# A change to a kernel

A Trainium2 kernel in raw Bass. Each change is traced through the code before it is run; then its result is given, and at the end why.

## The inputs

From the reference program:

~~~python
kernel_name = 'mk_adj_preln_d1_adj_r2_957e18'
_drawn_inputs = setup_inputs
def setup_inputs(seed: int=0):
    np.random.seed(seed)
    _w = jnp.asarray
    def _rec_inputs():
        import jax
        import jax.numpy as jnp
        _gk = jax.random.key(seed)
        x = -0.0002928 + 1 * jax.random.normal(jax.random.fold_in(_gk, 1), (16, 512, 256), jnp.float32)
        _a = jax.random.bernoulli(jax.random.fold_in(_gk, 2), 0.015625, (512, 512))
        _af = _a.astype(jnp.float32)
        adj = _af
        return (x, adj)
    x, adj = _rec_inputs()
    def _L0_gnn_setup():
        import jax, jax.numpy as jnp
        import numpy as np
        B, N, D, H = (4, 1024, 256, 8)
        HD = D // H
        key = jax.random.key(seed)
        ks = jax.random.split(key, 10)
        x = jax.random.normal(ks[0], (B, N, D), dtype=jnp.float32)
        adj = (jax.random.uniform(ks[1], (N, N)) < 0.1).astype(jnp.float32)
        s = 1.0 / np.sqrt(D)
        Wq = jax.random.normal(ks[2], (D, D), dtype=jnp.float32) * s
        Wk = jax.random.normal(ks[3], (D, D), dtype=jnp.float32) * s
        Wv = jax.random.normal(ks[4], (D, D), dtype=jnp.float32) * s
        Wo = jax.random.normal(ks[5], (D, D), dtype=jnp.float32) * s
        bq = jnp.zeros((D,), jnp.float32)
        bk = jnp.zeros((D,), jnp.float32)
        bv = jnp.zeros((D,), jnp.float32)
        bo = jnp.zeros((D,), jnp.float32)
        return {'x': x, 'adj': adj, 'Wq': Wq, 'bq': bq, 'Wk': Wk, 'bk': bk, 'Wv': Wv, 'bv': bv, 'Wo': Wo, 'bo': bo}
    _L0_gnn_all = _L0_gnn_setup()
    _L0_gnn_in = {k: v for k, v in _L0_gnn_all.items() if k in ('Wq', 'bq', 'Wk', 'bk', 'Wv', 'bv', 'Wo', 'bo')}
    del _L0_gnn_all
    return {'x': x, 'adj': adj, 'L0_gnn_Wq': _L0_gnn_in['Wq'], 'L0_gnn_bq': _L0_gnn_in['bq'], 'L0_gnn_Wk': _L0_gnn_in['Wk'], 'L0_gnn_bk': _L0_gnn_in['bk'], 'L0_gnn_Wv': _L0_gnn_in['Wv'], 'L0_gnn_bv': _L0_gnn_in['bv'], 'L0_gnn_Wo': _L0_gnn_in['Wo'], 'L0_gnn_bo': _L0_gnn_in['bo']}
def setup_inputs(seed=0):
    import zlib
    import numpy as np
    out = dict(_drawn_inputs(seed))
    spreads = {'L0_gnn_bq': (0.0, 0.724),
     'L0_gnn_bk': (0.0, 0.8),
     'L0_gnn_bv': (0.0, 0.1),
     'L0_gnn_bo': (0.0, 0.1)}
    factors = {}
    for name, (base, spread) in spreads.items():
        noise = np.random.default_rng([zlib.crc32(name.encode()), seed]).standard_normal(out[name].shape)
        drawn = base * np.exp(spread * noise) if base else spread * noise
        out[name] = jnp.asarray(drawn.astype(out[name].dtype))
    for name, factor in factors.items():
        out[name] = (out[name] * factor).astype(out[name].dtype)
    return out
~~~

## The kernel

This version passes the check below. Parts that the changes do not touch are left out, as marked.

~~~python
import math
from contextlib import ExitStack
import concourse.bass as bass
from concourse import mybir
HEADS = 8
EPS = 1e-5
MASKED = 1e9
MASK_UNIT = 625.0
MASK_SCALE = -1600000.0
def gnn_attention(nc, x, adj, Wq, bq, Wk, bk, Wv, bv, Wo, bo, out):
    fp32 = mybir.dt.float32
    fp32r = mybir.dt.float32r
    ALU = mybir.AluOpType
    ACT = mybir.ActivationFunctionType
    B, N, D = x.shape
    P = 128
    HD = D // HEADS
    TT = N // P
    DT = D // P
    G = P // HD
    GROUPS = DT * B
    SCALE = 1.0 / math.sqrt(HD)
    MROW = 3 * HD
    KROWS = MROW + 2
    assert N == 512 and D == 256 and G == 4 and TT == 4 and DT == 2
    SLOTS = 2 * TT
    MAX_AHEAD = 6
    PV_BEHIND = 2
    FIRST_SLOT = -9
    LAST_SLOT = SLOTS * B + 2
    JOBS = ("v0", "q1", "k1", "o0", "v1", "o1", "q0", "k0")
    JOB_OF = (1, 1, 1, -1, 1, -1, 2, 2)
    FIRST_JOBS = {-8: ("q0", 0), -7: ("k0", 0), -6: ("q1", 0), -5: ("k1", 0), -4: ("v0", 0), -3: ("v1", 0), -2: (None, 0),
                  -1: (None, 0), 0: ("q0", 1), 1: ("k0", 1), 2: ("q1", 1), 3: ("k1", 1), 5: ("v0", 1)}
    BIAS_SLOT = -2
    H_AT = 3
    SUMS_BEHIND = 5
    SCALAR_SOON = (1, 4, 5, 6)
    SCALAR_FOURTH = (1, 5)
    SCALAR_SECOND = (1, 2, 3, 4, 5, 6, 7)
    VECTOR_FIRST = (2, 3, 7)
    WARM_UP = 68
    KEEP_WARM = 10
    STEPS = 8
    x_tiles = x.rearrange("b (t p) d -> b p t d", p=P)
    out_tiles = out.rearrange("b (t p) d -> b p t d", p=P)
    ctx = ExitStack()
    with ctx:
        def sb(name, shape, dt=fp32):
            return ctx.enter_context(nc.sbuf_tensor(name, shape, dt))
        def sem(name):
            return ctx.enter_context(nc.semaphore(name))
        ident = sb("ident", [P, P])
        mask_diag = sb("mask_diag", [P, P], fp32r)
        ones = sb("ones", [P, HD])
        adj_raw = sb("adj_raw", [P, TT, N])
        mask = sb("mask", [P, TT, N])
# ... lines 58 to 65 left out
        x_in = [sb(f"x_in{i}", [P, TT, D]) for i in range(2)]
# ... lines 67 to 74 left out
        rstd = sb("rstd", [P, TT])
        mean_rstd = sb("mean_rstd", [P, TT])
        shift = sb("shift", [P, TT])
        normed = sb("normed", [P, TT, D])
        hT_hi = [sb(f"hT_hi{i}", [P, DT, N], fp32r) for i in range(2)]
        hT_lo = [sb(f"hT_lo{i}", [P, DT, N], fp32r) for i in range(2)]
# ... lines 81 to 85 left out
        masked_out = [sb(f"masked_out{i}", [P, N]) for i in range(2)]
        row_max = [sb(f"row_max{g}", [P, G, TT]) for g in range(DT)]
        max_rows = [sb(f"max_rows{g}", [G * TT, 2, P], fp32r) for g in range(DT)]
        probsT = [sb(f"probsT{k}", [P, G, N]) for k in range(TT)]
        sums = [sb(f"sums{g}", [P, G, N]) for g in range(DT)]
        sum_cols = sb("sum_cols", [P, N // HD, HD])
        inv_cols = sb("inv_cols", [P, N // HD])
        inv_sum = sb("inv_sum", [P, N // HD, HD])
        attnT = [[sb(f"attnT{i}{g}", [P, N]) for g in range(DT)] for i in range(2)]
        y = sb("y", [P, TT, D])
        def bank(name):
            return ctx.enter_context(nc.psum_tensor(name, [P, N], fp32))
        ps_max = [bank(f"ps_max{j}") for j in range(G)]
        ps_prob = [bank(f"ps_prob{i}") for i in range(2)]
        ps_attn = bank("ps_attn")
        ps_job = bank("ps_job")
        last_bank = (ps_job, ps_max[1], ps_max[2], ps_max[0])
        loaded = {n: sem(f"loaded_{n}") for n in ("Wq", "Wk", "Wv", "Wo", "bqk", "bv", "bo", "adj")}
        ident_ready = sem("ident_ready")
# ... lines 105 to 119 left out
        res_loaded = sem("res_loaded")
        stats_ready = sem("stats_ready")
        mean_var_ready = sem("mean_var_ready")
        rs_step = sem("rs_step")
        normed_ready = sem("normed_ready")
        res_ready = sem("res_ready")
        h_done = [sem(f"h_done{d}") for d in range(DT)]
# ... lines 127 to 130 left out
        job_taken = {j: sem(f"job_taken_{j}") for j in JOBS}
# ... lines 132 to 141 left out
        probs_ready = sem("probs_ready")
        added = sem("added")
        attn_done = sem("attn_done")
        sums_done = sem("sums_done")
# ... lines 146 to 150 left out
        last_taken = sem("last_taken")
        stored = sem("stored")
        def wait(eng, s, value):
            if value > 0:
                eng.wait_ge(s, value)
        def has(b):
            return 0 <= b < B
        def has_group(n):
            return 0 <= n < GROUPS
        def job_at(s):
            if s in FIRST_JOBS:
                return FIRST_JOBS[s]
            b, f = divmod(s, SLOTS)
            j = JOBS[f]
            b += JOB_OF[f]
            if s < 0 or not has(b) or (j[0] == "o" and b == B - 1):
                return None, 0
            return j, b
        def job_bank(s):
            return ps_attn if s < 0 and s % 2 else ps_job
        def job_before(s):
            for at in range(s - 1, FIRST_SLOT - 1, -1):
                j, b = job_at(at)
                if j and job_bank(at) is job_bank(s):
                    return j, b
            return None, 0
        def bank_of(q):
            s, j = divmod(q, G)
            return ps_max[0] if j == 2 else ps_prob[(3 * s + min(j, 2)) % 2]
        def bank_user(q):
            s, j = divmod(q, G)
            if j == 2:
                return q - G
            s, i = divmod(3 * s + min(j, 2) - 2, 3)
            return s * G + (0, 1, 3)[i]
        def by_matrix(q):
            s, j = divmod(q, G)
            return ((j == 1 and s % SLOTS not in SCALAR_SECOND) or (j == 3 and s % SLOTS not in SCALAR_FOURTH) or q < 2
                    or s >= SLOTS * B - MAX_AHEAD)
        def by_vector(q):
            return not by_matrix(q) and q % G == 0 and q // G % SLOTS in VECTOR_FIRST
        def seeds(q):
            return sum(not by_matrix(i) and by_vector(i) == by_vector(q) for i in range(q + 1))
        def group_summed(s):
            n, k = divmod(s - SUMS_BEHIND, TT)
            return n if k == 0 and has_group(n) else None
        def halves_h(s):
            if s == FIRST_SLOT:
                return [(0, d) for d in range(DT)]
            if s in (-1, 5):
                return [(1 + (s > 0), d) for d in range(DT)]
            b, d = s // SLOTS + 2, s % SLOTS - H_AT
            return [(b, d)] if 0 <= d < DT and has(b) and b > 2 else []
        def h_bank(b, d):
            if b == 1:
                return (ps_attn, ps_job)[d]
            return ps_max[1 if b > 2 else 1 + d]
        def turned_bank(n):
            return ps_prob[1] if n == 0 else ps_max[1]
        def stats_slots(b):
            if b < 4:
                return [None, [-8] * TT, [2] * TT, [3, 3, 4, 4]][b]
            return [SLOTS * (b - 4) + i for i in (6, 7, 7, 8)]
        def norm_slots(b):
            if b < 3:
                return [None, [-5, -5, -4, -4], [4] * TT][b]
            return [SLOTS * (b - 3) + i for i in (6, 6, 7, 8)]
        def tiles_at(s, slots):
            for b in range(1, B):
                for t in range(TT):
                    if slots(b)[t] == s:
                        yield b, t
        def group_maxima(s):
            n, k = divmod(s + 2, TT)
            return n if k == 0 and has_group(n) else None
        def max_order(s):
            return (3, 0, 1, 2) if group_summed(s) is not None else (0, 1, 2, 3)
        def maxima(s, j):
            return (s + MAX_AHEAD) * G + max_order(s).index(j) + 1
        def adds(n, k, j):
            return (n * (TT - 1) + k - 1) * G + j + 1
        block = ctx.enter_context(nc.Block())
        @block.sync
        def _(sp):
            for t in range(TT):
                sp.dma_start(x_in[0][:, t, :], x_tiles[0][:, t, :]).then_inc(x_first[t], 16)
            def load_weight(w, src):
                sp.dma_start(w_raw[w][:, :, :], src.rearrange("(t p) n -> p t n", p=P)).then_inc(loaded["W" + w], 16)
            load_weight("q", Wq)
            load_weight("k", Wk)
            for w, src in (("q", bq), ("k", bk)):
                sp.dma_start(b_col[w][:, :], src.rearrange("(t p) -> p t", p=P),
                             allow_slow_non_contiguous=True).then_inc(loaded["bqk"], 16)
            sp.dma_start(x_in[1][:, :, :], x_tiles[1]).then_inc(x_loaded[1], 16)
            load_weight("v", Wv)
            sp.dma_start(adj_raw[:, :, :], adj.rearrange("(t p) k -> p t k", p=P)).then_inc(loaded["adj"], 16)
            load_weight("o", Wo)
            sp.dma_start(b_col["v"][:, :], bv.rearrange("(t p) -> p t", p=P),
                         allow_slow_non_contiguous=True).then_inc(loaded["bv"], 16)
            sp.dma_start(bo_row[:, :], bo.partition_broadcast(P)).then_inc(loaded["bo"], 16)
            def load_x(b):
                wait(sp, normed_ready, (b - 1) * TT)
                sp.dma_start(x_in[b % 2][:, :, :], x_tiles[b]).then_inc(x_loaded[b % 2], 16)
            def stack_up(n):
                b, g = divmod(n, DT)
                wait(sp, job_taken[f"q{g}"], b + 1)
                wait(sp, job_taken[f"k{g}"], b + 1)
                for j in range(G):
                    if n >= DT:
                        sp.wait_ge(scores_done, (n - 1) * TT * G - G + j + 1)
                    for r, (a, z, step) in enumerate(((0, 4, 3), (0, 3, 2), (1, 4, 2))):
                        row_tile, head = slice(r * HD, (r + 1) * HD), slice(j * HD, (j + 1) * HD)
                        sp.dma_start(stacks[g][row_tile, :, j, :].bitcast(fp32),
                                     parts[g][head, a:z:step, :].bitcast(fp32)).then_inc(stacked[g][j], 16)
            def stack_maxima(n):
                g = n % DT
                wait(sp, max_rows_ready, n + 1)
                wait(sp, scores_done, (n - 1) * TT * G)
                for part in range(2):
                    to = stacks[g][MROW + part:MROW + part + 1, 0, :, :].bitcast(fp32)
                    sp.dma_start(to.rearrange("o j (t c) -> o (j t) c", c=P),
                                 max_rows[g][:, part, :].bitcast(fp32)).then_inc(max_stacked[g], 16)
            def load_residual(b):
                wait(sp, stored, 32 * b)
                sp.dma_start(y[:, :, :], x_tiles[b]).then_inc(res_loaded, 16)
            def store(b, n):
                wait(sp, job_taken[f"o{n}"], b + 1)
                tiles = slice(2 * n, 2 * n + 2)
                sp.dma_start(out_tiles[b][:, tiles, :], y[:, tiles, :]).then_inc(stored, 16)
            load_x(2)
            stack_up(0)
            load_x(3)
            stack_maxima(0)
            for b in range(B):
                stack_up(2 * b + 1)
                if has(b + 4) and b > 0:
                    load_x(b + 4)
                stack_maxima(2 * b + 1)
# ... lines 289 to 293 left out
                    store(b - 1, 0)
                if has(b + 1):
                    stack_maxima(2 * b + 2)
                if has(b - 1):
                    store(b - 1, 1)
                load_residual(b)
            for n in range(DT):
                sp.wait_ge(last_taken, 2 * n + 2)
                tiles = slice(2 * n, 2 * n + 2)
                sp.dma_start(out_tiles[B - 1][:, tiles, :], y[:, tiles, :]).then_inc(stored, 16)
            sp.wait_ge(stored, 32 * B)
        @block.gpsimd
        def _(pool):
            def inverse_deviation(b):
                done = b * STEPS
                wait(pool, mean_var_ready, (b + 1) * TT)
                pool.tensor_scalar(var_eps[:, :], mean_var[b % 2][:, :, 1], EPS, None, ALU.add).then_inc(rs_step, 1)
                wait(pool, rs_step, done + 1)
                pool.tensor_tensor(rs_guess[:, :], var_eps[:, :], minus_half[:, :], ALU.pow).then_inc(rs_step, 1)
                wait(pool, rs_step, done + 2)
                pool.tensor_tensor(rs_square[:, :], rs_guess[:, :], rs_guess[:, :], ALU.mult).then_inc(rs_step, 1)
                wait(pool, rs_step, done + 3)
                pool.tensor_tensor(rs_error[:, :], rs_square[:, :], var_eps[:, :], ALU.mult).then_inc(rs_step, 1)
                wait(pool, rs_step, done + 4)
                pool.tensor_scalar(rs_factor[:, :], rs_error[:, :], -0.5, 1.5, ALU.mult, ALU.add).then_inc(rs_step, 1)
                wait(pool, rs_step, done + 5)
                wait(pool, normed_ready, b * TT)
                pool.tensor_tensor(rstd[:, :], rs_guess[:, :], rs_factor[:, :], ALU.mult).then_inc(rs_step, 1)
                wait(pool, rs_step, done + 6)
                pool.tensor_tensor(mean_rstd[:, :], mean_var[b % 2][:, :, 0], rstd[:, :], ALU.mult).then_inc(rs_step, 1)
                wait(pool, rs_step, done + 7)
                pool.tensor_scalar(shift[:, :], mean_rstd[:, :], -1.0, None, ALU.mult).then_inc(rs_step, 1)
            pool.memset(ident[:, :], 0.0).then_inc(ident_ready, 1)
            pool.wait_ge(ident_ready, 1)
# ... lines 328 to 331 left out
            inverse_deviation(0)
            pool.memset(ones[:, :], 1.0).then_inc(consts_ready, 1)
            pool.wait_ge(consts_ready, 2)
            for g in range(DT):
# ... lines 336 to 340 left out
            pool.tensor_copy(bv_wide[:, :, :],
                             b_col["v"][:, :].unsqueeze(2).to_broadcast([P, DT, P])).then_inc(bv_wide_ready, 1)
            def add(n, k, j):
                g = n % DT
                wait(pool, probs_ready, (n * TT + k) * G + j + 1)
                if k == 1:
                    wait(pool, sums_done, n - 1)
                    first = probsT[0][:, j, :]
                else:
                    wait(pool, added, adds(n, k - 1, j))
                    first = sums[g][:, j, :]
                pool.tensor_tensor(sums[g][:, j, :], first, probsT[k][:, j, :], ALU.add).then_inc(added, 1)
            def residual(b):
                wait(pool, res_loaded, 16 * (b + 1))
                pool.wait_ge(c_ready, 1)
                pool.tensor_tensor(y[:, :, :], y[:, :, :],
                                   c_row[:, :].unsqueeze(1).to_broadcast([P, TT, D]), ALU.add).then_inc(res_ready, 1)
            pool.wait_ge(split_hi_ready, 3)
            pool.tensor_tensor(w_lo["v"][:, :, :], w_raw["v"][:, :, :], w_hi["v"][:, :, :].bitcast(fp32),
                               ALU.subtract).then_inc(weights_ready, 1)
            for n in range(GROUPS):
                b, g = divmod(n, DT)
                if g == 0 and has(b - 1):
                    residual(b - 1)
                if g == 1 and has(b + 3):
                    inverse_deviation(b + 3)
                for k in range(1, TT if n < GROUPS - 1 else 2):
                    for j in range(G):
                        add(n, k, j)
                    if n == 0 and k == 1:
                        inverse_deviation(2)
            residual(B - 1)
        @block.tensor
        def _(pe):
            pe.wait_ge(ident_ready, 2)
            for _ in range(WARM_UP):
                pe.transpose(ps_job[:, :P], ident[:, :], ident[:, :])
            def keep_warm():
                for _ in range(KEEP_WARM):
                    pe.transpose(ps_prob[0][:, :P], ident[:, :], ident[:, :])
            def quad(s):
                n, t = divmod(s + MAX_AHEAD, TT)
                if not has_group(n):
                    return
                b, g = divmod(n, DT)
                if t == 0:
                    wait(pe, job_hi[f"q{g}"], b + 1)
                    wait(pe, job_hi[f"k{g}"], b + 1)
                if s >= 0:
                    wait(pe, max_taken, (n * TT + t) * G)
                if has_group((s - 1) // TT):
                    wait(pe, probs_ready, (s - 1) * G + 3)
                if group_summed(s - 1) is not None:
                    pe.wait_ge(sums_turned, group_summed(s - 1) + 1)
                for j in (0, 1, 2, 3) if s < 0 else (0, 2, 3, 1):
                    for its, d in halves_h(s - 1):
                        if h_bank(its, d) is ps_max[j]:
                            pe.wait_ge(h_taken[d], its + 1)
                    if j == 1 and group_maxima(s - 1):
                        pe.wait_ge(max_rows_ready, group_maxima(s - 1) + 1)
                    if s < 0:
                        wait(pe, max_taken, (n * TT + t - 1) * G + j + 1)
                    rows = slice(j * HD, (j + 1) * HD)
                    mm = pe.matmul(ps_max[j][:, :], part_hi[f"q{g}"][rows, t * P:(t + 1) * P],
                                   part_hi[f"k{g}"][rows, :], start=True, stop=True)
                mm.then_inc(max_done, 1)
            def guest(s, j):
                if has_group((s + MAX_AHEAD) // TT):
                    wait(pe, max_taken, maxima(s, j))
            def attend(s):
                n, k = divmod(s - PV_BEHIND, TT)
                if not has_group(n):
                    return
                b, g = divmod(n, DT)
                wait(pe, probs_ready, (n * TT + k + 1) * G)
                if k == 0:
                    wait(pe, attn_ready, n)
                    wait(pe, job_taken["v0"], b + 1)
                    wait(pe, job_taken["v1"], b + 1)
                if n == 0 and k == 0:
                    pe.wait_ge(h_taken[0], 2)
                for j in range(G):
                    h = g * G + j
                    mm = pe.matmul(ps_attn[j * HD:(j + 1) * HD, :], v_sb[b % 2][:, k, h * HD:(h + 1) * HD],
                                   probsT[k][:, j, :], start=(k == 0), stop=(k == TT - 1))
                mm.then_inc(attn_done, 1)
            def add_up(s):
                n = group_summed(s)
                if n is None:
                    return
                if n < GROUPS - 1:
                    wait(pe, added, adds(n, TT - 1, G - 1))
                    guest(s, 3)
                    for j in range(G):
                        mm = pe.matmul(ps_max[3][j * HD:(j + 1) * HD, :], ones[:, :], sums[n % DT][:, j, :],
                                       start=True, stop=True)
                    mm.then_inc(sums_done, 1)
            def add_last(k):
                n = GROUPS - 1
                if k == 1:
                    pe.wait_ge(added, adds(n, 1, G - 1))
                else:
                    pe.wait_ge(probs_ready, (n * TT + k + 1) * G)
                for j in range(G):
                    of = sums[n % DT] if k == 1 else probsT[k]
                    mm = pe.matmul(ps_max[3][j * HD:(j + 1) * HD, :], ones[:, :], of[:, j, :],
                                   start=(k == 1), stop=(k == TT - 1))
                if k == TT - 1:
                    mm.then_inc(sums_done, 1)
            def unit(s, j):
                n, k = divmod(s, TT)
                if not has_group(n):
                    return
                b, g = divmod(n, DT)
                q = s * G + j
                dst = bank_of(q)
                if k == 0:
                    wait(pe, stacked[g][j], (b + 1) * 48)
                    if j == 0:
                        wait(pe, max_stacked[g], (b + 1) * 32)
                if by_matrix(q):
                    wait(pe, probs_ready, bank_user(q) + 1)
                    if q == 0:
                        pe.wait_ge(maskT_ready, TT)
                        pe.wait_ge(minus_ready, DT)
                    if q == 1:
                        pe.wait_ge(max_rows_ready, 1)
                    pe.matmul(dst[:, :], mask_diag[:, :], maskT[:, k, :], start=True, stop=False)
                else:
                    wait(pe, seeded_first if by_vector(q) else seeded, seeds(q))
                pe.matmul(dst[:, :], stacks[g][:KROWS, 1, j, k * P:(k + 1) * P], stacks[g][:KROWS, 0, j, :],
                          start=False, stop=True, skip_group_check=not by_matrix(q)).then_inc(scores_done, 1)
            def turn_maxima(s):
                n = group_maxima(s)
                if n is None:
                    return
                wait(pe, max_taken, (n + 1) * TT * G)
                if n == 0:
                    pe.wait_ge(maskT_ready, TT)
                else:
                    guest(s, 1)
                pe.transpose(turned_bank(n)[:TT * G, :P], row_max[n % DT][:, :, :].rearrange("p j t -> p (j t)"),
                             ident[:, :]).then_inc(max_turned, 1)
            def turn_h(s):
                for b, d in halves_h(s):
                    if b == 2:
                        guest(s, 1 + d)
                    elif b > 2:
                        guest(s, 1)
                        wait(pe, h_taken[1 - d], b + d)
                    elif b == 1:
                        pe.wait_ge(job_taken["v1"], 1)
                        pe.wait_ge(c_ready, 1)
                    wait(pe, normed_ready, (b + 1) * TT)
                    for t in range(TT):
                        mm = pe.transpose(h_bank(b, d)[:, t * P:(t + 1) * P], normed[:, t, d * P:(d + 1) * P], ident[:, :])
                    mm.then_inc(h_done[d], 1)
            QK_PASSES = ((0, 1), (2, 3), (4,), (5,))
            V_PASSES = ((0, 1, 2, 3), (4, 5, 6, 7), (8, 9), (10, 11))
            def job(s, part):
                j, b = job_at(s)
                if j is None:
                    return
                kind, n = j[0], int(j[1])
                dst = job_bank(s)
                if part == 0:
                    before, its = job_before(s)
                    if before:
                        wait(pe, job_taken[before], its + 1)
                hi, lo = hT_hi[b % 2], hT_lo[b % 2]
                if kind in "qk":
                    cols = slice(n * P, (n + 1) * P)
                    if part == 0:
                        wait(pe, weights_ready, 2)
                        for d in range(DT):
                            wait(pe, h_taken[d], b + 1)
                    for i in QK_PASSES[part]:
                        d, term = divmod(i, 3)
                        weight = (w_hi, w_hi, w_lo)[term][kind]
                        moving = (hi, lo, hi)[term]
                        mm = pe.matmul(dst[:, :], weight[:, d, cols], moving[:, d, :], start=(i == 0), stop=(i == 5))
                elif kind == "v":
                    if part == 0:
                        wait(pe, weights_ready, 3)
                        for d in range(DT):
                            wait(pe, h_taken[d], b + 1)
                    for i in V_PASSES[part]:
                        t, rest = divmod(i, 6)
                        d, term = divmod(rest, 3)
                        rows = slice((2 * n + t) * P, (2 * n + t + 1) * P)
                        mm = pe.matmul(dst[:, t * D:(t + 1) * D], (hi, hi, lo)[term][:, d, rows],
                                       (w_hi, w_lo, w_hi)[term]["v"][:, d, :], start=(rest == 0), stop=(rest == 5))
                else:
                    if part == 0:
                        wait(pe, attn_ready, 2 * b + 2)
                    t, g = divmod(part, DT)
                    rows = slice((2 * n + t) * P, (2 * n + t + 1) * P)
                    mm = pe.matmul(dst[:, t * D:(t + 1) * D], attnT[b % 2][g][:, rows], w_raw["o"][:, g, :],
                                   start=(g == 0), stop=(g == DT - 1))
                if part == 3:
                    mm.then_inc(job_done[j], 1)
            def value_bias():
                pe.wait_ge(job_taken["v0"], 1)
                pe.wait_ge(bv_wide_ready, 1)
                pe.wait_ge(loaded["Wo"], 16)
                for g in range(DT):
                    mm = pe.matmul(ps_job[:, :D], bv_wide[:, g, :], w_raw["o"][:, g, :], start=(g == 0),
                                   stop=(g == DT - 1))
                mm.then_inc(c_done, 1)
            def last_output(g):
                b = B - 1
                pe.wait_ge(attn_ready, 2 * b + g + 1)
                if g == 0:
                    pe.wait_ge(job_taken["o1"], b)
                for t in range(TT):
                    pe.matmul(last_bank[t][:, :D], attnT[b % 2][g][:, t * P:(t + 1) * P], w_raw["o"][:, g, :],
                              start=(g == 0), stop=(g == DT - 1)).then_inc(last_done[g], 1)
            def turn_adj(k):
                if k >= 2:
                    pe.wait_ge(maskT_ready, k - 1)
                if k == 0:
                    pe.wait_ge(loaded["adj"], 16)
                for t in range(TT):
                    mm = pe.transpose(ps_prob[k % 2][:, t * P:(t + 1) * P], adj_raw[:, t, k * P:(k + 1) * P], ident[:, :])
                mm.then_inc(adj_turned, 1)
            for s in range(FIRST_SLOT, LAST_SLOT):
                quad(s)
                attend(s)
                add_up(s)
                if s == LAST_SLOT - 3:
                    add_last(1)
                unit(s, 0)
                job(s, 0)
                unit(s, 1)
                turn_h(s)
                job(s, 1)
                turn_maxima(s)
                unit(s, 2)
                job(s, 2)
                unit(s, 3)
                job(s, 3)
                if s == FIRST_SLOT:
                    keep_warm()
                if s in (-7, -6):
                    turn_adj(2 * s + 14)
                    turn_adj(2 * s + 15)
                if s == BIAS_SLOT:
# ... lines 588 to 596 left out
        def _(dve):
            def maximum(s, i):
                n, t = divmod(s + MAX_AHEAD, TT)
                if not has_group(n):
                    return
                j = max_order(s)[i]
                if i == 0:
                    wait(dve, max_done, n * TT + t + 1)
                if n == 0 and t == 0 and i == 0:
                    dve.wait_ge(mask_ready, 1)
                wait(dve, max_taken, (n * TT + t) * G + i - 1)
                dve.tensor_tensor_reduce(masked_out[i % 2][:, :], ps_max[j][:, :], mask[:, t, :], 1.0, -3e38, ALU.add, ALU.max,
                                         row_max[n % DT][:, j, t:t + 1]).then_inc(max_taken, 1)
            def low_maxima(s):
                n = group_maxima(s)
                if n is None:
                    return
                rows = max_rows[n % DT]
                wait(dve, max_hi_ready, n + 1)
                dve.tensor_tensor(rows[:, 1, :], turned_bank(n)[:TT * G, :P], rows[:, 0, :].bitcast(fp32),
                                  ALU.subtract).then_inc(max_rows_ready, 1)
            def seed_first(s):
                q = s * G
                if not 0 <= q < GROUPS * TT * G or not by_vector(q):
                    return
                wait(dve, probs_ready, bank_user(q) + 1)
                dve.tensor_scalar(bank_of(q)[:, :], maskT[:, q // G % TT, :].bitcast(fp32), MASK_SCALE, None,
                                  ALU.mult).then_inc(seeded_first, 1)
            def low_part(s):
                j, b = job_at(s - 1)
                if j is None or j[0] not in "qk":
                    return
                kind, g = j[0], int(j[1])
                wait(dve, job_hi[j], b + 1)
                dve.scalar_tensor_tensor(out=part_lo[j], in0=job_bank(s - 1)[:, :], scalar=b_col[kind][:, g:g + 1],
                                         in1=part_hi[j].bitcast(fp32), op0=ALU.add,
                                         op1=ALU.subtract).then_inc(job_taken[j], 1)
            def take_out(s):
                j, b = job_at(s - 1)
                if j is None or j[0] != "o":
                    return
                n = int(j[1])
                wait(dve, job_done[j], b + 1)
                wait(dve, res_ready, b + 1)
                dve.tensor_tensor(y[:, 2 * n:2 * n + 2, :], ps_job[:, :].rearrange("p (t n) -> p t n", n=D),
                                  y[:, 2 * n:2 * n + 2, :], ALU.add).then_inc(job_taken[j], 1)
            def take_last(t):
                dve.wait_ge(last_done[1], t + 1)
                if t == 0:
                    dve.wait_ge(res_ready, B)
                dve.tensor_tensor(y[:, t, :], last_bank[t][:, :D], y[:, t, :], ALU.add).then_inc(last_taken, 1)
            def low_h(s):
                for b, d in halves_h(s):
                    wait(dve, h_hi_ready[d], b + 1)
                    dve.scalar_tensor_tensor(out=hT_lo[b % 2][:, d, :], in0=h_bank(b, d)[:, :], scalar=0.0,
                                             in1=hT_hi[b % 2][:, d, :].bitcast(fp32), op0=ALU.max,
                                             op1=ALU.subtract).then_inc(h_taken[d], 1)
            def turn_sums(n):
                wait(dve, sums_done, n + 1)
                wait(dve, inv_cols_ready, n)
                dve.transpose(sum_cols[:, :, :].rearrange("p c i -> p (c i)"), ps_max[3][:, :]).then_inc(sums_turned, 1)
            def invert(n):
                dve.wait_ge(sums_turned, n + 1)
                wait(dve, inv_ready, n)
                dve.reciprocal(inv_cols[:, :], sum_cols[:, :, 0]).then_inc(inv_cols_ready, 1)
                dve.wait_ge(inv_cols_ready, n + 1)
                wait(dve, attn_ready, n)
                dve.transpose(inv_sum[:, :, :],
                              inv_cols[:, :].unsqueeze(2).to_broadcast([P, N // HD, HD])).then_inc(inv_ready, 1)
            def normalize(n):
                b, g = divmod(n, DT)
                wait(dve, inv_ready, n + 1)
                wait(dve, attn_done, (n + 1) * TT)
                wait(dve, job_done["o1"], b - 1)
                dve.tensor_tensor(attnT[b % 2][g][:, :], ps_attn[:, :],
                                  inv_sum[:, :, :].rearrange("p c i -> p (c i)"), ALU.mult).then_inc(attn_ready, 1)
            def moments(b, t):
                if b == 0:
                    dve.wait_ge(x_first[t], 16)
                elif t == 0:
                    wait(dve, x_loaded[b % 2], (b + b % 2) // 2 * 16)
                    wait(dve, rs_step, (b - 1) * STEPS)
                dve.bn_stats(stats[b % 2][:, t, :], x_in[b % 2][:, t, :]).then_inc(stats_ready, 1)
            def aggregate(b, t):
                wait(dve, stats_ready, b * TT + t + 1)
                dve.bn_aggr(mean_var[b % 2][:, t, :], stats[b % 2][:, t, :]).then_inc(mean_var_ready, 1)
            def layer_norm(s):
                for b, t in tiles_at(s, stats_slots):
                    moments(b, t)
                    aggregate(b, t)
            def weight_low(w, n):
                dve.wait_ge(split_hi_ready, n)
                dve.tensor_tensor(w_lo[w][:, :, :], w_raw[w][:, :, :], w_hi[w][:, :, :].bitcast(fp32),
                                  ALU.subtract).then_inc(weights_ready, 1)
            for t in range(TT):
                moments(0, t)
                if t > 0:
                    aggregate(0, t - 1)
            aggregate(0, TT - 1)
            dve.wait_ge(loaded["Wq"], 16)
            dve.tensor_scalar(w_raw["q"][:, :, :], w_raw["q"][:, :, :], SCALE, None,
                              ALU.mult).then_inc(scaled_ready, 1)
            weight_low("k", 1)
            weight_low("q", 2)
            dve.wait_ge(loaded["bqk"], 32)
            dve.tensor_scalar(b_col["q"][:, :], b_col["q"][:, :], SCALE, None, ALU.mult).then_inc(bias_ready, 1)
            for s in range(FIRST_SLOT, LAST_SLOT):
                take_out(s)
                if s == BIAS_SLOT + 1:
                    dve.wait_ge(c_done, 1)
                    dve.wait_ge(loaded["bo"], 16)
                    dve.tensor_tensor(c_row[:, :], ps_job[:, :D], bo_row[:, :], ALU.add).then_inc(c_ready, 1)
                if s == -7:
                    dve.wait_ge(bias_ready, 1)
                low_part(s)
                n = group_summed(s)
                maximum(s, 0)
                maximum(s, 1)
                maximum(s, 2)
                if n is None:
                    maximum(s, 3)
                    low_maxima(s)
                else:
                    turn_sums(n)
                    maximum(s, 3)
                    invert(n)
                    normalize(n)
# ... lines 724 to 726 left out
                if s == -8:
                    dve.wait_ge(loaded["adj"], 16)
                    dve.tensor_scalar(mask[:, :, :], adj_raw[:, :, :], 1.0, MASKED,
                                      ALU.subtract, ALU.mult).then_inc(mask_ready, 1)
            for t in range(TT):
                take_last(t)
        @block.scalar
        def _(act):
            def weight_high(w):
                act.wait_ge(loaded["W" + w], 16)
                act.activation(w_hi[w][:, :, :], w_raw[w][:, :, :], ACT.Copy).then_inc(split_hi_ready, 1)
            def exponential(s, j):
                n, k = divmod(s, TT)
                if not has_group(n):
                    return
                q = s * G + j
                wait(act, scores_done, q + 1)
                if j == 0:
                    wait(act, attn_done, (n - 1) * TT + k + 1)
                if j == 0 and n > 0:
                    wait(act, added, adds(n - 1, max(k, 1), G - 1))
                act.activation(probsT[k][:, j, :], bank_of(q)[:, :], ACT.Exp).then_inc(probs_ready, 1)
            def seed(s, j):
                q = s * G + j
                if not 0 <= q < GROUPS * TT * G or by_matrix(q) or by_vector(q):
                    return
                k = q // G % TT
                if q < 4:
                    act.wait_ge(maskT_ready, TT)
                wait(act, probs_ready, bank_user(q) + 1)
                if j == 2 and has_group((s + MAX_AHEAD) // TT):
                    act.wait_ge(max_taken, maxima(s, 0))
                act.activation(bank_of(q)[:, :], maskT[:, k, :].bitcast(fp32), ACT.Copy,
                               scale=MASK_SCALE).then_inc(seeded, 1)
            def high_part(s):
                j, b = job_at(s - 1)
                if j is None or j[0] not in "qk":
                    return
                kind, g = j[0], int(j[1])
                wait(act, job_done[j], b + 1)
                if s == -7:
                    act.wait_ge(bias_ready, 1)
                for head in range(G):
                    wait(act, stacked[g][head], b * 48)
                wait(act, max_done, (2 * b + g - 1) * TT)
                act.activation(part_hi[j], job_bank(s - 1)[:, :], ACT.Identity,
                               bias=b_col[kind][:, g:g + 1]).then_inc(job_hi[j], 1)
            def take_v(s):
                j, b = job_at(s - 1)
                if j is None or j[0] != "v":
                    return
                n = int(j[1])
                wait(act, job_done[j], b + 1)
                wait(act, attn_done, (b - 1) * DT * TT - 2 * (1 - n))
                act.activation(v_sb[b % 2][:, 2 * n:2 * n + 2, :], job_bank(s - 1)[:, :].rearrange("p (t n) -> p t n", n=D),
                               ACT.Copy).then_inc(job_taken[j], 1)
            def high_h(s):
                for b, d in halves_h(s):
                    wait(act, h_done[d], b + 1)
                    wait(act, job_done["v1"], b - 1)
                    act.activation(hT_hi[b % 2][:, d, :], h_bank(b, d)[:, :], ACT.Relu).then_inc(h_hi_ready[d], 1)
            def take_maxima(s):
                n = group_maxima(s)
                if n is None:
                    return
                wait(act, max_turned, n + 1)
                wait(act, max_stacked[n % DT], n // DT * 32)
                act.activation(max_rows[n % DT][:, 0, :], turned_bank(n)[:TT * G, :P], ACT.Copy).then_inc(max_hi_ready, 1)
            def norm(b, t):
                if t == 0:
                    wait(act, rs_step, (b + 1) * STEPS)
                    for d in range(DT):
                        wait(act, h_done[d], b)
                act.activation(normed[:, t, :], x_in[b % 2][:, t, :], ACT.Identity, bias=shift[:, t:t + 1],
                               scale=rstd[:, t:t + 1]).then_inc(normed_ready, 1)
            weight_high("k")
            act.wait_ge(scaled_ready, 1)
            weight_high("q")
            for t in range(TT):
                norm(0, t)
            act.wait_ge(ident_ready, 2)
            act.activation(mask_diag[:, :], ident[:, :], ACT.Copy, scale=MASK_SCALE).then_inc(diag_ready, 1)
            for s in range(FIRST_SLOT, LAST_SLOT):
                tiles = list(tiles_at(s, norm_slots))
                high_part(s)
                take_v(s)
                seed(s, 0)
                exponential(s - 1, 3)
                seed(s, 1)
                early = tiles[:len(tiles) // 2]
                for b, t in early:
                    norm(b, t)
                soon = s % SLOTS in SCALAR_SOON
                if soon:
                    seed(s, 2)
                exponential(s, 0)
                if not soon:
                    seed(s, 2)
                seed(s, 3)
                exponential(s, 1)
                take_maxima(s)
                high_h(s)
                exponential(s, 2)
                for b, t in tiles[len(early):]:
                    norm(b, t)
                if s == -9:
# ... lines 833 to 838 left out
_INS = ['x', 'adj', 'L0_gnn_Wq', 'L0_gnn_bq', 'L0_gnn_Wk', 'L0_gnn_bk', 'L0_gnn_Wv', 'L0_gnn_bv', 'L0_gnn_Wo',
        'L0_gnn_bo']
def kernel(**inputs):
# ... lines 842 to 847 left out
    for name in _INS:
        a = _np.ascontiguousarray(inputs[name])
        arrays[f"in_{name}_dram"] = a
        args.append(nc.dram_tensor(f"in_{name}_dram", a.shape, _mybir.dt.from_np(a.dtype), kind="ExternalInput").ap())
    args.append(nc.dram_tensor("out_0_dram", arrays["in_x_dram"].shape, _mybir.dt.float32, kind="ExternalOutput").ap())
# ... lines 853 to 856 left out
~~~

## The check

Each version is built for the chip and then run in the instruction-level simulator with its race detector on. The run must end, and the outputs must be finite and agree with the reference within bounds. A version can fail by a data race, a semaphore race, a deadlock, NaN or inf, wrong values, a read of memory that it has not written, or a refusal by the build. The simulator fills memory that was never written with NaN and refuses most reads of bytes that still belong to an earlier tile.

## Change 1, to the kernel above

~~~diff
--- before.py
+++ after.py
@@ -35,10 +35,11 @@
     BIAS_SLOT = -2
     H_AT = 3
     SUMS_BEHIND = 5
-    SCALAR_SOON = (1, 4, 5, 6)
-    SCALAR_FOURTH = (1, 5)
+    VECTOR_FIRST = (2, 3, 7)
     SCALAR_SECOND = (1, 2, 3, 4, 5, 6, 7)
-    VECTOR_FIRST = (2, 3, 7)
+    SCALAR_FOURTH = (0, 1, 5, 7)
+    SCALAR_SOON = (1, 5)
+    VALUES_LEAD = (0, 2, 3, 4, 6, 7)
     WARM_UP = 68
     KEEP_WARM = 10
     STEPS = 8
@@ -92,7 +93,7 @@
         inv_cols = sb("inv_cols", [P, N // HD])
         inv_sum = sb("inv_sum", [P, N // HD, HD])
         attnT = [[sb(f"attnT{i}{g}", [P, N]) for g in range(DT)] for i in range(2)]
-        y = sb("y", [P, TT, D])
+        y = [sb(f"y{i}", [P, TT, D]) for i in range(2)]
         def bank(name):
             return ctx.enter_context(nc.psum_tensor(name, [P, N], fp32))
         ps_max = [bank(f"ps_max{j}") for j in range(G)]
@@ -210,11 +211,11 @@
         def stats_slots(b):
             if b < 4:
                 return [None, [-8] * TT, [2] * TT, [3, 3, 4, 4]][b]
-            return [SLOTS * (b - 4) + i for i in (6, 7, 7, 8)]
+            return [SLOTS * (b - 4) + i for i in (3, 4, 4, 8)]
         def norm_slots(b):
             if b < 3:
                 return [None, [-5, -5, -4, -4], [4] * TT][b]
-            return [SLOTS * (b - 3) + i for i in (6, 6, 7, 8)]
+            return [SLOTS * (b - 3) + i for i in (7, 7, 8, 8)]
         def tiles_at(s, slots):
             for b in range(1, B):
                 for t in range(TT):
@@ -227,8 +228,10 @@
             return (3, 0, 1, 2) if group_summed(s) is not None else (0, 1, 2, 3)
         def maxima(s, j):
             return (s + MAX_AHEAD) * G + max_order(s).index(j) + 1
+        def added_blocks(n):
+            return TT - 1 if 0 < n < GROUPS - 1 else 1
         def adds(n, k, j):
-            return (n * (TT - 1) + k - 1) * G + j + 1
+            return (sum(added_blocks(i) for i in range(n)) + k - 1) * G + j + 1
         block = ctx.enter_context(nc.Block())
         @block.sync
         def _(sp):
@@ -271,12 +274,12 @@
                     sp.dma_start(to.rearrange("o j (t c) -> o (j t) c", c=P),
                                  max_rows[g][:, part, :].bitcast(fp32)).then_inc(max_stacked[g], 16)
             def load_residual(b):
-                wait(sp, stored, 32 * b)
-                sp.dma_start(y[:, :, :], x_tiles[b]).then_inc(res_loaded, 16)
+                wait(sp, stored, 32 * (b - 1))
+                sp.dma_start(y[b % 2][:, :, :], x_tiles[b]).then_inc(res_loaded, 16)
             def store(b, n):
                 wait(sp, job_taken[f"o{n}"], b + 1)
                 tiles = slice(2 * n, 2 * n + 2)
-                sp.dma_start(out_tiles[b][:, tiles, :], y[:, tiles, :]).then_inc(stored, 16)
+                sp.dma_start(out_tiles[b][:, tiles, :], y[b % 2][:, tiles, :]).then_inc(stored, 16)
             load_x(2)
             stack_up(0)
             load_x(3)
@@ -300,7 +303,7 @@
             for n in range(DT):
                 sp.wait_ge(last_taken, 2 * n + 2)
                 tiles = slice(2 * n, 2 * n + 2)
-                sp.dma_start(out_tiles[B - 1][:, tiles, :], y[:, tiles, :]).then_inc(stored, 16)
+                sp.dma_start(out_tiles[B - 1][:, tiles, :], y[(B - 1) % 2][:, tiles, :]).then_inc(stored, 16)
             sp.wait_ge(stored, 32 * B)
         @block.gpsimd
         def _(pool):
@@ -353,7 +356,8 @@
             def residual(b):
                 wait(pool, res_loaded, 16 * (b + 1))
                 pool.wait_ge(c_ready, 1)
-                pool.tensor_tensor(y[:, :, :], y[:, :, :],
+                rows = y[b % 2]
+                pool.tensor_tensor(rows[:, :, :], rows[:, :, :],
                                    c_row[:, :].unsqueeze(1).to_broadcast([P, TT, D]), ALU.add).then_inc(res_ready, 1)
             pool.wait_ge(split_hi_ready, 3)
             pool.tensor_tensor(w_lo["v"][:, :, :], w_raw["v"][:, :, :], w_hi["v"][:, :, :].bitcast(fp32),
@@ -364,7 +368,7 @@
                     residual(b - 1)
                 if g == 1 and has(b + 3):
                     inverse_deviation(b + 3)
-                for k in range(1, TT if n < GROUPS - 1 else 2):
+                for k in range(1, added_blocks(n) + 1):
                     for j in range(G):
                         add(n, k, j)
                     if n == 0 and k == 1:
@@ -429,11 +433,15 @@
                 if n is None:
                     return
                 if n < GROUPS - 1:
-                    wait(pe, added, adds(n, TT - 1, G - 1))
+                    last = added_blocks(n)
+                    wait(pe, added, adds(n, last, G - 1))
+                    wait(pe, probs_ready, (n + 1) * TT * G)
                     guest(s, 3)
-                    for j in range(G):
-                        mm = pe.matmul(ps_max[3][j * HD:(j + 1) * HD, :], ones[:, :], sums[n % DT][:, j, :],
-                                       start=True, stop=True)
+                    for k in range(last, TT):
+                        for j in range(G):
+                            of = sums[n % DT] if k == last else probsT[k]
+                            mm = pe.matmul(ps_max[3][j * HD:(j + 1) * HD, :], ones[:, :], of[:, j, :],
+                                           start=(k == last), stop=(k == TT - 1))
                     mm.then_inc(sums_done, 1)
             def add_last(k):
                 n = GROUPS - 1
@@ -564,17 +572,25 @@
                     mm = pe.transpose(ps_prob[k % 2][:, t * P:(t + 1) * P], adj_raw[:, t, k * P:(k + 1) * P], ident[:, :])
                 mm.then_inc(adj_turned, 1)
             for s in range(FIRST_SLOT, LAST_SLOT):
-                quad(s)
-                attend(s)
+                if s % SLOTS in VALUES_LEAD:
+                    attend(s)
+                    quad(s)
+                else:
+                    quad(s)
+                    attend(s)
                 add_up(s)
                 if s == LAST_SLOT - 3:
                     add_last(1)
                 unit(s, 0)
                 job(s, 0)
                 unit(s, 1)
-                turn_h(s)
+                late = s >= 0 and s % SLOTS == H_AT
+                if not late:
+                    turn_h(s)
                 job(s, 1)
                 turn_maxima(s)
+                if late:
+                    turn_h(s)
                 unit(s, 2)
                 job(s, 2)
                 unit(s, 3)
@@ -638,13 +654,14 @@
                 n = int(j[1])
                 wait(dve, job_done[j], b + 1)
                 wait(dve, res_ready, b + 1)
-                dve.tensor_tensor(y[:, 2 * n:2 * n + 2, :], ps_job[:, :].rearrange("p (t n) -> p t n", n=D),
-                                  y[:, 2 * n:2 * n + 2, :], ALU.add).then_inc(job_taken[j], 1)
+                rows = y[b % 2][:, 2 * n:2 * n + 2, :]
+                dve.tensor_tensor(rows, ps_job[:, :].rearrange("p (t n) -> p t n", n=D), rows, ALU.add).then_inc(job_taken[j], 1)
             def take_last(t):
                 dve.wait_ge(last_done[1], t + 1)
                 if t == 0:
                     dve.wait_ge(res_ready, B)
-                dve.tensor_tensor(y[:, t, :], last_bank[t][:, :D], y[:, t, :], ALU.add).then_inc(last_taken, 1)
+                rows = y[(B - 1) % 2][:, t, :]
+                dve.tensor_tensor(rows, last_bank[t][:, :D], rows, ALU.add).then_inc(last_taken, 1)
             def low_h(s):
                 for b, d in halves_h(s):
                     wait(dve, h_hi_ready[d], b + 1)
@@ -680,10 +697,20 @@
             def aggregate(b, t):
                 wait(dve, stats_ready, b * TT + t + 1)
                 dve.bn_aggr(mean_var[b % 2][:, t, :], stats[b % 2][:, t, :]).then_inc(mean_var_ready, 1)
+            def norm(b, t):
+                if t == 0:
+                    wait(dve, rs_step, (b + 1) * STEPS)
+                    for d in range(DT):
+                        wait(dve, h_done[d], b)
+                dve.tensor_scalar(normed[:, t, :], x_in[b % 2][:, t, :], rstd[:, t:t + 1], shift[:, t:t + 1], ALU.mult,
+                                  ALU.add).then_inc(normed_ready, 1)
             def layer_norm(s):
                 for b, t in tiles_at(s, stats_slots):
                     moments(b, t)
                     aggregate(b, t)
+                for b, t in tiles_at(s, norm_slots):
+                    if b > 2:
+                        norm(b, t)
             def weight_low(w, n):
                 dve.wait_ge(split_hi_ready, n)
                 dve.tensor_tensor(w_lo[w][:, :, :], w_raw[w][:, :, :], w_hi[w][:, :, :].bitcast(fp32),
@@ -708,9 +735,13 @@
                     dve.tensor_tensor(c_row[:, :], ps_job[:, :D], bo_row[:, :], ALU.add).then_inc(c_ready, 1)
                 if s == -7:
                     dve.wait_ge(bias_ready, 1)
-                low_part(s)
                 n = group_summed(s)
-                maximum(s, 0)
+                if s % SLOTS in VALUES_LEAD or s < 0:
+                    low_part(s)
+                    maximum(s, 0)
+                else:
+                    maximum(s, 0)
+                    low_part(s)
                 maximum(s, 1)
                 maximum(s, 2)
                 if n is None:
@@ -744,7 +775,9 @@
                 if j == 0:
                     wait(act, attn_done, (n - 1) * TT + k + 1)
                 if j == 0 and n > 0:
-                    wait(act, added, adds(n - 1, max(k, 1), G - 1))
+                    wait(act, added, adds(n - 1, min(max(k, 1), added_blocks(n - 1)), G - 1))
+                if j == 0 and n == 1 and k > 1:
+                    act.wait_ge(sums_done, 1)
                 act.activation(probsT[k][:, j, :], bank_of(q)[:, :], ACT.Exp).then_inc(probs_ready, 1)
             def seed(s, j):
                 q = s * G + j
@@ -807,11 +840,11 @@
             act.wait_ge(ident_ready, 2)
             act.activation(mask_diag[:, :], ident[:, :], ACT.Copy, scale=MASK_SCALE).then_inc(diag_ready, 1)
             for s in range(FIRST_SLOT, LAST_SLOT):
-                tiles = list(tiles_at(s, norm_slots))
+                tiles = [(b, t) for b, t in tiles_at(s, norm_slots) if b < 3]
+                exponential(s - 1, 3)
                 high_part(s)
                 take_v(s)
                 seed(s, 0)
-                exponential(s - 1, 3)
                 seed(s, 1)
                 early = tiles[:len(tiles) // 2]
                 for b, t in early:
~~~

### Trace

1. The diff, hunk by hunk.
- Constants: `SCALAR_FOURTH` gains 0 and 7, `SCALAR_SOON` shrinks to (1, 5), and `VALUES_LEAD` is new.
- `y` becomes two SBUF buffers.
- `stats_slots(b)` for b >= 4 changes to offsets (3, 4, 4, 8); `norm_slots(b)` for b >= 3 changes to (7, 7, 8, 8).
- `added_blocks` is new; `adds`, pool's add loop, `add_up` and the exponential waits use it.
- `load_residual` waits `32 * (b - 1)` on `stored`; residual, stores, `take_out` and `take_last` index `y[b % 2]`.
- PE: attend may precede quad, and `turn_h` may follow `turn_maxima`.
- DVE: `norm` for b > 2 moves here from ScalarE; `low_part` may follow `maximum(s, 0)`.
- ScalarE: `exponential(s - 1, 3)` moves to the head of the slot, and its norms are limited to b < 3.

2. Seeds. Does q=3, now seeded by ScalarE at slot 0, accumulate properly? `bank_of(3)` is `ps_prob[(0+2)%2]`, that is `ps_prob[0]`. Unit q=0 wrote that bank with a `start=True` matmul over 128 partitions and 512 columns, so the written bits are set and the later start=False matmul adds onto the seed. `bank_user(3)`: divmod(0+2-2, 3) = (0, 0), so q=0, and the seed waits `probs_ready` 1. `exponential(0,0)` precedes `seed(0,3)` on ScalarE. The seeds in one slot still run 0, 1, 2, 3, so `seeds(q)` matches the increment order. Slot 7 behaves alike: q=31 waits for q=28's exponential, which is issued earlier.

3. Sums of group 0. `added_blocks(0)` is 1, so pool does k=1 only and `adds(0,1,3)` = 4. At s=5 `add_up` waits `added` 4 and `probs_ready` 16, then runs k=1 (sums[0]), 2 and 3 (probsT[2], probsT[3]) into `ps_max[3]`, start at k=1 and stop at k=3. The four heads lie in four different quadrants, so their start flags do not clear one another. Can ScalarE overwrite probsT[2] too soon? At s=6, n=1, k=2, `act.wait_ge(sums_done, 1)` holds it. At k=0 and k=1 the wait is `adds(0,1,3)` = 4, which covers pool's reads of probsT[0] and probsT[1]. For n=1, `adds(1,1,0)` = 5, the next increment in order. For n=30, three blocks as before; for n=31, one block. This part is consistent.

4. `VALUES_LEAD`. At s=2 attend waits `probs_ready` 4 and `h_taken[0]` 2; the exponentials of slot 0 end at ScalarE slot 1, and the h half was taken at slot -1. At s=10, n=2, it waits `attn_ready` 2, produced by `normalize(1)` in DVE slot 9. Neither needs quad of the same slot, so the exchange makes no cycle. `low_part` after `maximum` matters only at s=1 (job q0 of batch 1), and ScalarE's `high_part(1)` does not wait on DVE slot 1's maxima.

5. `stats_slots`, by hand. `stats_slots(3)` remains `[3, 3, 4, 4]`. `stats_slots(4)` was 6, 7, 7, 8 and is now 8*0 + (3, 4, 4, 8) = 3, 4, 4, 8. Do the two batches interleave? `tiles_at(3, stats_slots)` loops b outside and t inside: it yields (3,0), (3,1), (4,0). Tiles (3,2) and (3,3) come only at slot 4.
 `layer_norm` does, for each tile, `moments(b, t)` and then `aggregate(b, t)`, and `aggregate` has `wait(dve, stats_ready, b * TT + t + 1)`. The count assumes that tiles are measured in batch order.
 - After batch 0, `stats_ready` is 4.
 - Slot -8, batch 1: 8.
 - Slot 2, batch 2: 12.
 - Slot 3, (3,0): 13, wait 13. (3,1): 14, wait 14.
 - Slot 3, (4,0): `moments` raises it to 15; `aggregate(4, 0)` waits 4*4+0+1 = 17.
 Who can supply 16 and 17? The only printed increment of `stats_ready` is in `moments`, on DVE itself. The next calls, (3,2) and (3,3), lie behind this wait in DVE's own stream. DVE blocks for ever.

6. Does anything earlier save or pre-empt this? `moments(4,0)` first waits `x_loaded[0]` 32, which needs `load_x(4)`, which needs `normed_ready` 12 from ScalarE's norm of batch 2 at slot 4. If that chain completes, the count in step 5 blocks; if it does not, DVE is stopped one instruction sooner. Either way DVE does not leave slot 3. The call of `layer_norm` is in a left-out part of the DVE loop (lines 724 to 726), but its signature takes s, and the diff does not touch the call.

7. The rest of the cascade: no DVE maxima for slot 4 means `max_taken` stops. PE's later quad waits, such as `wait(pe, max_taken, (n * TT + t) * G)` at slot 5, are never met, so PE, ScalarE, pool and sync stop in turn.

8. Would later batches be in order? Batch 4's last tile is at slot 8 and batch 5's first at 11, so only the pair 3 and 4 crosses.

9. DVE `norm(3, 0)` at slot 7: waits `rs_step` 32 and `h_done` 3. `inverse_deviation(3)` waits `normed_ready` 12 before writing rstd, so ScalarE's increments all precede DVE's. The `tensor_scalar` operands are SBUF [P, 1] fp32 scalars of one dtype, which is legal.

10. `load_residual(2)` waits `stored` 32 when four stores (64) have been issued. Could store(1,0)'s 16 stand in for store(0,1)'s? `load_residual(1)` waits on nothing; whether the completion of store(0,1) is ordered before store(1,0) is issued is left open. The Trainium skill's DMA page says that DMAs sharing one semaphore can satisfy a partial wait early, and that completion is not FIFO per issuing engine. This is left as a doubt: a possible semaphore race over `y[0]`. It is reached only after batch 1's outputs, at slots past 16, long after slot 3.

11. Weighing. The wait for 17 with a count of 15, on the only engine that increments that semaphore, fails on every schedule and comes in slot 3. The `stored` wait would come later and is never reached. The run is expected to stop with DVE stuck in `aggregate(4, 0)`, or at the x load just before it: a deadlock.

Verdict before the run: it deadlocks (chance of passing: 2 in 100).

### Result

The version deadlocked.

~~~text
DeadlockException: Deadlock detected!
simulate(): machine quiescent with 19 timeline(s) still parked — deadlock:
  core 0 I-105: parked on SemWait { wait: SyncWait { sync_type: semaphore, id: 132, ant_name: Some("normed_ready"), wait_mode: sem_ge_imm, wait_value: Some(12), wait_reg: None }, receive_overhead_ns: 0 }
  core 0 I-2728: parked on SemWait { wait: SyncWait { sync_type: semaphore, id: 154, ant_name: Some("job_taken_k1"), wait_mode: sem_ge_imm, wait_value: Some(2), wait_reg: None }, receive_overhead_ns: 12 }
  core 0 I-7470: parked on SemWait { wait: SyncWait { sync_type: semaphore, id: 122, ant_name: Some("x_loaded0"), wait_mode: sem_ge_imm, wait_value: Some(32), wait_reg: None }, receive_overhead_ns: 11 }
  core 0 I-961: parked on SemWait { wait: SyncWait { sync_type: semaphore, id: 130, ant_name: Some("mean_var_ready"), wait_mode: sem_ge_imm, wait_value: Some(16), wait_reg: None }, receive_overhead_ns: 35 }
  core 0 I-9776: parked on SemWait { wait: SyncWait { sync_type: semaphore, id: 169, ant_name: Some("max_taken"), wait_mode: sem_ge_imm, wait_value: Some(41), wait_reg: None }, receive_overhead_ns: 8 }
[cut]
~~~

## Trying a fix

Step 6's alternative happened, but its loop was not traced. DVE waits in `moments(4, 0)`, slot 3, for `x_loaded0` 32. That needs `load_x(4)`, parked on `normed_ready` 12. ScalarE's `norm(2, 2)` and `norm(2, 3)` follow `seed(4, 2)`, parked on `max_taken` 41, which is DVE's slot 4. The new `stats_slots` offset 3 closes this loop; step 5's count of 17 lay behind it. Likely owners of the other waits are pool (16) and PE (`job_taken_k1` 2); the message is cut. Batch 4 must be measured after ScalarE's slot 4 norms and after batch 3: its old slots 6, 7, 7, 8 do that, while later batches keep theirs. For step 10's doubt a wait is also added, so that earlier batches' stores land before `store(b, 0)` is issued.

~~~diff
--- before.py
+++ after.py
@@ -210,6 +210,6 @@
             return ps_prob[1] if n == 0 else ps_max[1]
         def stats_slots(b):
-            if b < 4:
-                return [None, [-8] * TT, [2] * TT, [3, 3, 4, 4]][b]
+            if b < 5:
+                return [None, [-8] * TT, [2] * TT, [3, 3, 4, 4], [6, 7, 7, 8]][b]
             return [SLOTS * (b - 4) + i for i in (3, 4, 4, 8)]
         def norm_slots(b):
@@ -278,4 +278,6 @@
                 sp.dma_start(y[b % 2][:, :, :], x_tiles[b]).then_inc(res_loaded, 16)
             def store(b, n):
+                if n == 0:
+                    wait(sp, stored, 32 * b)
                 wait(sp, job_taken[f"o{n}"], b + 1)
                 tiles = slice(2 * n, 2 * n + 2)
~~~

Batch 4 now follows batch 3 and the slot 4 norms, and batch 5 starts at slot 11, after `load_x(5)` can get `normed_ready` 16 from slot 8. Before `store(b, 0)` exactly 32 * b has been issued on `stored`, so the new wait ends and orders later increments behind the counted ones. The risk is a hidden fault in the moved norms, the sums or left-out lines; the printed counts agree, so passing is likely. Chance of passing: 85 in 100.

The patched version passed the check.

The run confirms the slot move for batch 4; the patched version was not run on a chip. That hunk cures the loop and gives up the earlier statistics of batch 4 alone; placing batch 2's norms ahead of `seed(4, 2)` would also break the loop, but DVE would then stop in `aggregate(4, 0)`, at the count of 17. The need for the added `stored` wait is unproven by this run, which carries it. The calls of `load_x(4)` and `layer_norm` rest on left-out lines.

## Why change 1 failed

The rule comes from the code: a wait must not precede, on its own queue, work that its increment depends on. Before the change, batch 4's first `moments` stood in slot 6, behind DVE's slot 4 maxima and so ahead of nothing that ScalarE's norms of batch 2 still needed. The same slots kept batch 3's tiles ahead of batch 4's, as the count in `aggregate` assumes. The same waits would hang a chip.

The trace in hindsight. The outcome was reached by a partly wrong cause. Step 5 found the early move of batch 4, which decides the case, but took the stall to be the count.

Step 5: "`moments` raises it to 15". DVE parked inside `moments(4, 0)`, with `stats_ready` at 14.

Step 11: "the wait for 17 with a count of 15 [...] fails on every schedule". That wait is never reached. Step 6 named the x wait but left it open and did not follow it through ScalarE's slot 4.

Step 7: "never met, so PE [...] stop". PE likely parks earlier, in `job(4, 0)`.

Steps 5 and 6 rested on the left-out calls of `layer_norm` and `load_x(4)`.

By these two runs step 10's `stored` doubt was neither confirmed nor refuted: the failing run stopped before it, and the patched version carries a wait against it.

To carry over. When a tile's statistics move to an earlier slot, follow its input load's wait back through every engine to see whether it needs work queued behind the moved instruction, and check that tiles sharing a counting semaphore still run in the order that its waits count them.
